# A change to a kernel

A Trainium2 kernel in raw Bass. Each change is traced through the code before it is run; then its result is given, and at the end why.

## The inputs

From the reference program:

~~~python
kernel_name = 'mk_recurrent_d2_jaxref_r8_4292d5'
~~~

The reference program's inputs, by name, type and shape:

~~~text
L0_attn_q: float32 [8, 512, 128]
L0_attn_W_query: float32 [16, 128, 8]
L0_attn_W_key: float32 [16, 128, 8]
L0_attn_W_val: float32 [16, 128, 8]
L0_attn_W_out: float32 [16, 8, 128]
L0_ffn_norm_w: float32 [128]
L0_ffn_w_macro: float32 [4, 128]
L0_ffn_w_micro: float32 [4, 2, 128]
L0_ffn_w1: float32 [8, 256, 128]
L0_ffn_w2: float32 [8, 128, 256]
L1_attn_random_phases: float32 [128]
L1_attn_W_mag: float32 [128, 128]
L1_attn_b_mag: float32 [128]
L1_attn_W_q: float32 [128, 128]
L1_attn_b_q: float32 [128]
L1_attn_ln_g: float32 [512]
L1_attn_ln_b: float32 [512]
L1_attn_W1: float32 [256, 512]
L1_attn_b1: float32 [256]
L1_attn_W2: float32 [128, 256]
L1_attn_b2: float32 [128]
L1_ffn_router_w: float32 [8, 128]
L1_ffn_w1: float32 [128, 1024]
L1_ffn_w2: float32 [1024, 128]
~~~

## The kernel

This version passes the check below. Parts that the changes do not touch are left out, as marked.

~~~python
from contextlib import ExitStack
import numpy as np
import concourse.bass as bass
from concourse import mybir
F32 = mybir.dt.float32
F32R = mybir.dt.float32r
BF16 = mybir.dt.bfloat16
ALU = mybir.AluOpType
ACT = mybir.ActivationFunctionType
AX = mybir.AxisListType
P = 128
B, S, D = 8, 512, 128
NT = S // P
H, HD = 16, 8
HJ = H // 2
PIECES = 3
# ... lines 17 to 22 left out
E0, F0 = 8, 256
C0 = E0 * F0 // P
LOOPS = 2
GROUPS = 4
E1 = 8
G1 = 2 * D
CTX = 4
# ... lines 30 to 33 left out
MAG = 2.5
# ... lines 35 to 43 left out
def build(nc, x, first, second, w1, w2, v1, v2, rows, out):
    ctx = ExitStack()
    with ctx:
# ... lines 47 to 52 left out
        def f_(name):
            return c_first[:, columns(FIRST, name)]
        def g_(name):
            return c_second[:, columns(SECOND, name)]
        ident, wq, wk, wv, wr = f_("ident"), f_("wq"), f_("wk"), f_("wv"), f_("wr")
        lower = f_("lower")
        wo, w_mag, w_q, wr1 = g_("wo"), g_("w_mag"), g_("w_q"), g_("wr1")
# ... lines 60 to 63 left out
        w2_sb, v2_sb = sb("w2_sb", [P, C0, D]), sb("v2_sb", [P, E1, D])
# ... lines 65 to 67 left out
        ones_row = sb("ones_row", [P, S])
        mean_col = sb("mean_col", [P, 1])
        half_pi = sb("half_pi", [P, 1])
        tiny = sb("tiny", [P, 1])
        b_mag_half = sb("b_mag_half", [P, 1])
        minus_half = sb("minus_half", [P, NT])
        euler = sb("euler", [P, NT * E1])
        phi, cos_phi, sin_phi = sb("phi", [P, S]), sb("cos_phi", [P, S]), sb("sin_phi", [P, S])
        w1g = sb("w1g", [P, CTX, G1 + 1])
        b1_all, b2_all = sb("b1_all", [P, G1]), sb("b2_all", [P, D])
        x_next, xin = sb("x_next", [P, NT, D]), sb("xin", [P, NT, D])
        z = sb("z", [P, NT, D])
        zs = sb("zs", [P, NT, D])
        bn6, mv, rstd = sb("bn6", [P, NT, 6]), sb("mv", [P, NT, 2]), sb("rstd", [P, NT])
        bn6_n, mv_n, rstd_n = sb("bn6_n", [P, NT, 6]), sb("mv_n", [P, NT, 2]), sb("rstd_n", [P, NT])
        ssq = sb("ssq", [P, NT])
        xT = sb("xT", [P, S])
        nT = sb("nT", [P, S])
        x_hi, x_lo = sb("x_hi", [P, S], F32R), sb("x_lo", [P, S], F32R)
        parts = sb("parts", [P, 2, PIECES, S], BF16)
        rest = sb("rest", [P, 2, S])
        q_st, k_st = sb("q_st", [P, 2, HJ, S], BF16), sb("k_st", [P, HJ, S], BF16)
        v_aug = sb("v_aug", [P, NT * H, 32])
        hid = sb("hid", [P, C0, S])
        part_y = sb("part_y", [P, 2, NT, D])
        smax = sb("smax", [P, NT, H])
        mrest = sb("mrest", [P, NT, HJ])
        mp = sb("mp", [P, NT, PIECES * HJ], BF16)
        mpt = sb("mpt", [PIECES * HJ, S], BF16)
        probs = sb("probs", [P, 2, 4, S])
        o_sb = sb("o_sb", [P, S])
        oden = sb("oden", [P, NT * 4, 1])
        on = sb("on", [P, NT, 4, 32])
        hT = sb("hT", [P, S])
        gate = sb("gate", [P, NT, D])
# ... lines 103 to 111 left out
        cw = sb("cw", [P, NT, E0])
        wsum = sb("wsum", [P, NT])
        gw, first_wins = sb("gw", [P, NT, GROUPS]), sb("first_wins", [P, NT, GROUPS])
        tg, wgt, turns, phq = (probs[:, 0, n, :] for n in range(4))
        ph_abs, cq, sq, wc = (probs[:, 1, n, :] for n in range(4))
        ga = probs[:, 0, 0:2, :].rearrange("p a (t g) -> p (a t) g", t=2)
        gT = probs[:, 0, 2:4, :]
        mem = sb("mem", [P, 2, S])
        mem_r, mem_i = mem[:, 0, :], mem[:, 1, :]
        ctxt, squares = hid[:, 8:12, :], hid[:, 12:15, :]
        ws, acc, inv = sb("ws", [P, S]), sb("acc", [P, S]), sb("inv", [P, S])
# ... lines 123 to 125 left out
        scr = [nc.dram_tensor(f"scr_{n}", [PIECES, 2, HD * HJ, S], BF16).ap() for n in "qk"]
        scr_m = nc.dram_tensor("scr_m", [2, PIECES * HJ, S], BF16).ap()
        zeros = nc.dram_tensor("zeros", [PIECES, HJ, S], BF16).ap()
        ps_s = psum("ps_s", [P, 4, S])
        ps_u = psum("ps_u", [P, 2, S])
        ps_y = psum("ps_y", [P, S])
        ps_m = psum("ps_m", [P, S])
        ps_u16 = ps_u[:, 0, :].bitcast(BF16)
        y_bank = (ps_y, ps_m)
        def sem(name):
            return ctx.enter_context(nc.semaphore(name))
        first_in, second_in, v_in = sem("first_in"), sem("second_in"), sem("v_in")
        w_in = sem("w_in")
        x_in, stored, zeroed = sem("x_in"), sem("stored"), sem("zeroed")
        set_up = sem("set_up")
        set_pool, set_pe, set_act = sem("set_pool"), sem("set_pe"), sem("set_act")
        met = sem("met")
        go = {n: sem(f"go_{n}") for n in ("pe", "act", "dve", "pool")}
        body = {}
# ... lines 145 to 152 stand in the diff
            body[name] = sem(name)
# ... lines 154 to 159 stand in the diff
        after = {}
        for n in range(UNITS):
            r_ = n % ROUND_UNITS
# ... lines 163 to 166 left out
        def _(e):
            def stack(in_body):
                for which in range(2):
                    e.wait_ge(w.parts_ok, which + 1)
                    e.dma_start(scr[which].rearrange("a h r n -> (h r) a n"), parts[:, which, :, :]
                                ).then_inc(w.scr_out, 16)
                if in_body:
                    e.wait_ge(w.s2_ps, 2 * 4 * NT)
                e.wait_ge(w.scr_out, 32)
                for which in range(2):
                    for half in range(2):
                        dst = k_st if which else q_st[:, half]
                        for pattern in (STACK_K if which else STACK_Q):
                            row, first_part, step, n = pattern
                            src = scr[which][first_part:first_part + 1 + step * (n - 1), half]
                            src = src.rearrange("c (k j) n -> k c (j n)", j=HJ)
                            if n > 1 and step == 0:
                                src = src.to_broadcast([HD, n, HJ * S])
# ... lines 185 to 187 left out
                for half in range(2):
                    e.dma_start(q_st[64 * half + ROWS:64 * half + ROWS + PIECES, half], zeros
                                ).then_inc(w.stack_in, 16)
            def shift(r):
                e.wait_ge(w.mpt_ok, r + 1)
                e.dma_start(scr_m[r], mpt[:, :]).then_inc(w.m_out, 16)
                e.wait_ge(w.m_out, 16 * (r + 1))
                src = scr_m[r].rearrange("(p g h a) n -> p g h a n", g=2, h=2, a=2)
                for half in range(2):
                    at = 64 * half + ROWS
                    for g in range(2):
                        e.dma_start(q_st[at:at + PIECES, half, 4 * r + 2 * g:4 * r + 2 * g + 2, :], src[:, g, half]
                                    ).then_inc(w.shift_ok, 16)
# ... lines 201 to 208 left out
            e.dma_start(hid[:, 0:4, :], w1.rearrange("p (a n) -> p a n", a=4)).then_inc(w_in, 16)
            e.dma_start(c_second[:, :], second).then_inc(second_in, 16)
            e.dma_start(rows_sb[:, :], rows).then_inc(second_in, 16)
            e.dma_start(hid[:, 4:6, :], v1.rearrange("p (a n) -> p a n", a=2)).then_inc(w_in, 16)
            e.wait_ge(set_pool, 1)
            e.dma_start(zeros, q_st[64:64 + PIECES, 0]).then_inc(zeroed, 16)
            e.wait_ge(zeroed, 16)
            stack(False)
            e.dma_start(w2_sb[:, :, :], w2.rearrange("p (c d) -> p c d", c=C0)).then_inc(v_in, 16)
            e.dma_start(v2_sb[:, :, :], v2.rearrange("p (c d) -> p c d", c=E1)).then_inc(v_in, 16)
# ... lines 219 to 239 left out
        def _(e):
            def transposed(src, dst, idt, done):
                for t in range(NT):
                    i = e.transpose(dst(t), src(t), idt)
                i.then_inc(done, 1)
            def next_T(in_body):
                e.wait_ge(w.nz_ok, 1)
# ... lines 247 to 255 stand in the diff
                    i = e.matmul(ps_s[:, 2, t * P:(t + 1) * P], nT[:, t * P:(t + 1) * P], wv, start=True, stop=True)
                i.then_inc(w.qkv_ps, 1)
            def unit(n):
                if n >= 2:
                    e.wait_ge(w.max_ok, n - 1)
                half, j = ORDER[n // 2] // HJ, ORDER[n // 2] % HJ
                for a in range(2):
                    t = 2 * (n % 2) + a
                    i = e.matmul(ps_s[:, t, :], q_st[:, half, j, t * P:(t + 1) * P], k_st[:, j, :],
                                 start=True, stop=True)
                i.then_inc(w.s1_ps, 1)
            def shift_rows(r):
                e.wait_ge(w.mp_ok, r + 1)
                e.wait_ge(w.h_ok, C0 * (r + 1))
                transposed(lambda t: mp[:, t, :], lambda t: ps_u16[0:PIECES * HJ, t * P:(t + 1) * P],
                           ident_b[:, :], w.mpt_ps)
            def second_product(bank, n, ex, t, weights, per):
                for c in range(per):
# ... lines 274 to 284 stand in the diff
                i = e.matmul(ps_y[:, 0:G1], ones[:, :], w1g[:, c, 0:G1], start=c == 0, stop=c == CTX - 1)
            for c in range(CTX):
                e.matmul(ps_m[:, 0:G1], hid[:, 8, c * P:(c + 1) * P], w1m[:, c, :], start=c == 0, stop=False)
            e.matmul(ps_m[:, 0:G1], ones[0:1, :], rows_sb[:, 0:G1], start=False, stop=True)
            i = e.matmul(ps_m[:, G1:G1 + D], ones[0:1, :], rows_sb[:, G1:G1 + D], start=True, stop=True)
            i.then_inc(set_act, 1)
            e.wait_ge(v_in, 32)
# ... lines 292 to 300 stand in the diff
                                     start=True, stop=True)
                    i.then_inc(w.lg_ps, 1)
                    e.wait_ge(w.hi_ok, loop + 1)
                    for i_ in range(C0):
                        n = C0 * loop + i_
                        if n >= 2:
                            e.wait_ge(w.h_ok, n - 1)
                        if loop and i_ == 0:
                            e.wait_ge(w.mpt_ok, 1)
                        u, cols = ps_u[:, i_ % 2, :], slice(i_ * P, (i_ + 1) * P)
# ... lines 311 to 314 left out
                        e.matmul(u, w1_hi[:, cols], x_lo[:, :], start=False, stop=True).then_inc(w.u_ps, 1)
                        for m in after.get((loop, i_), ()):
                            unit(m)
                    for ex in range(E0):
                        e.wait_ge(w.h_ok, C0 * loop + 2 * ex + 2)
# ... lines 320 to 326 stand in the diff
                                for m in after.get((loop, C0 + 2 * ex + t // 2), ()):
                                    unit(m)
                    if loop == 0:
                        shift_rows(0)
                def heads(g):
                    return [(0, 2 * g), (0, 2 * g + 1), (1, 2 * g), (1, 2 * g + 1)]
                def scores(v, pair):
                    g, kt = v // NT, v % NT
                    if v == 0:
                        e.wait_ge(w.max_ok, UNITS - 1 + pair)
                        e.wait_ge(w.shift_ok, 64)
                    else:
                        e.wait_ge(w.p_ok, 2 * (v - 1) + pair + 1)
                    if g == 2 and kt == 0:
                        e.wait_ge(w.shift_ok, 128)
                    for a in range(2):
                        half, j = heads(g)[2 * pair + a]
                        i = e.matmul(ps_s[:, 2 * pair + a, :], k_st[:, j, kt * P:(kt + 1) * P], q_st[:, half, j, :],
                                     start=True, stop=True)
                    i.then_inc(w.s2_ps, 1)
                def values(v):
                    g, kt = v // NT, v % NT
                    e.wait_ge(w.p_ok, 2 * v + 2)
                    if kt == 0:
                        if g >= 2:
                            e.wait_ge(w.o_ok, g - 1)
                        else:
                            e.wait_ge(w.mpt_ok, 2)
                    for a, (half, j) in enumerate(heads(g)):
                        i = e.matmul(ps_u[32 * a:32 * a + 32, g % 2, :], v_aug[:, kt * H + HJ * half + j, :],
                                     probs[:, v % 2, a, :], start=kt == 0, stop=kt == NT - 1,
                                     tile_position=(0, 32 * a))
                    i.then_inc(w.pv_ps, 1)
                def back(g):
                    e.wait_ge(w.o_ok, g + 1)
# ... lines 362 to 368 stand in the diff
                scores(0, 1)
                shift_rows(1)
                for v in range(4 * NT):
                    if v + 1 < 4 * NT:
                        scores(v + 1, 0)
                        scores(v + 1, 1)
# ... lines 375 to 381 stand in the diff
                e.wait_ge(w.hT_ok, 1)
# ... lines 383 to 390 stand in the diff
                e.wait_ge(w.xT_ok, LOOPS + 1)
                e.wait_ge(w.o_ok, 4)
                for t in range(NT):
# ... lines 394 to 401 stand in the diff
                for i_ in range(E1):
                    if i_ == 2:
                        e.wait_ge(w.v_ok, 1)
                    if i_ >= 4:
                        e.wait_ge(w.r_ok, i_ - 3)
                    u, cols = ps_s[:, i_ % 4, :], slice(i_ * P, (i_ + 1) * P)
                    e.matmul(u, v1_hi[:, cols], x_hi[:, :], start=True, stop=False)
                    e.matmul(u, v1_lo[:, cols], x_hi[:, :], start=False, stop=False)
                    if i_ == 0:
# ... lines 411 to 437 stand in the diff
                e.wait_ge(w.tg_ok, 1)
                e.wait_ge(w.ph_ok, 1)
                for t in range(NT):
                    e.wait_ge(w.ge_ok, t + 1)
                    for c in range(2):
                        i = e.transpose(ps_u[:, c, t * P:(t + 1) * P], ga[:, t, c * P:(c + 1) * P], ident)
# ... lines 444 to 447 left out
                for t in range(NT):
                    for c in range(2):
                        i = e.matmul(ps_u[:, 0, t * P:(t + 1) * P], gT[:, c, t * P:(t + 1) * P], w2m[:, c, :],
                                     start=c == 0, stop=c == 1)
                i.then_inc(w.mlp_ps, 1)
                second_of(7)
                meet(e, "pe")
# ... lines 455 to 463 stand in the diff
            def next_second():
                for which in range(2):
# ... lines 466 to 475 stand in the diff
            a(sin_phi[:, :], ws[:, :], ACT.Sin)
            a(cos_phi[:, :], ph_abs, ACT.Sin, bias=half_pi[:, :], scale=-1.0)
            e.wait_ge(set_act, 1)
            e.copy(b1_all[:, :], ps_m[:, 0:G1])
            e.copy(b2_all[:, :], ps_m[:, G1:G1 + D])
            meet(e, "act")
            with e.Fori(0, B):
                for loop in range(LOOPS):
                    e.wait_ge(w.zT_ps, loop + 1)
                    a(xT[:, :], ps_m[:, :], ACT.Copy, scale=f_("norm_w")).then_inc(w.xT_ok, 1)
                    for i in range(C0):
                        if i == 4:
                            e.wait_ge(w.lt_in, loop + 1)
                            a(lt[:, :, :], ld[:, :, :], ACT.Tanh, scale=0.5).then_inc(w.lt_ok, 1)
# ... lines 490 to 507 stand in the diff
                    for pair in range(2):
# ... lines 509 to 544 stand in the diff
                        e.wait_ge(w.za_ok, base if ex < 3 else n - 2)
                    weighted(LOOPS, ex, part_y[:, n % 2] if ex else gate)
                    if ex == 3:
# ... lines 548 to 550 left out
                    if ex == 5:
                        e.wait_ge(w.gT_ps, 1)
                        e.copy(gT[:, :, :], ps_u[:, :, :]).then_inc(w.gT_ok, 1)
                e.wait_ge(w.sum_ok, 1)
                a(gate[:, :, :], gate[:, :, :], ACT.Silu).then_inc(w.gate_ok, 1)
                meet(e, "act")
        @block.gpsimd
        def _(e):
            count = [0]
            def link(ins):
                count[0] += 1
                ins.then_inc(w.pool, 1)
                e.wait_ge(w.pool, count[0])
            def power(dst, src, scale, eps, done):
                link(e.tensor_scalar(dst, src, scale, eps, ALU.mult, ALU.add))
# ... lines 566 to 575 left out
            with e.Fori(0, B):
                count[0] = 0
                e.tensor_copy(xin[:, :, :], x_next[:, :, :]).then_inc(w.x_used, 1)
                def accumulate(n, ex, dst, last_in):
                    e.wait_ge(w.yc_ok, n + 1)
                    link_in = e.tensor_tensor(dst[:, :, :], dst[:, :, :], part_y[:, n % 2], ALU.add)
                    link_in.then_inc(w.za_ok, 1)
                for loop in range(LOOPS):
# ... lines 584 to 595 stand in the diff
                e.wait_ge(w.xT_ok, LOOPS + 1)
                e.tensor_tensor(ctxt[:, 0, :], xT[:, :], cos_phi[:, :], ALU.mult).then_inc(w.c01_ok, 1)
                e.wait_ge(w.sg_in, 1)
# ... lines 599 to 611 stand in the diff
                        e.wait_ge(w.var_ok, 1)
                        power(rstd[:, :], var[:, :], 1.0, 1e-5, w.rstd_ok)
                    e.wait_ge(w.yc_ok, n + 1)
                    if ex > 1:
                        e.wait_ge(w.za_ok, n - 1)
                    e.tensor_tensor(gate[:, :, :], gate[:, :, :], part_y[:, n % 2], ALU.add).then_inc(w.za_ok, 1)
                meet(e, "pool")
        @block.vector
        def _(e):
# ... lines 621 to 625 left out
            tt, ts, stt = e.tensor_tensor, e.tensor_scalar, e.scalar_tensor_tensor
            count = [0]
            def link(ins):
                count[0] += 1
                ins.then_inc(w.dve, 1)
                e.wait_ge(w.dve, count[0])
            def reduce_turns(chain, x_, t_):
                chain(ts(t_, x_, float(1 / (2 * np.pi)), ROUND, ALU.mult, ALU.add))
                chain(ts(t_, t_, ROUND, None, ALU.subtract))
                chain(stt(x_, t_, -TWO_PI_A, x_, ALU.mult, ALU.add))
                chain(stt(x_, t_, -TWO_PI_B, x_, ALU.mult, ALU.add))
            def norm_stats(src, bn, m, done):
                for t in range(NT):
                    i = e.bn_stats(bn[:, t, :], src[:, t, :])
                link(i)
# ... lines 641 to 643 left out
            def norm_apply(src, dst, m, r, done):
                for t in range(NT):
                    i = ts(dst[:, t, :], src[:, t, :], m[:, t, 0:1], r[:, t:t + 1], ALU.subtract, ALU.mult)
                i.then_inc(done, 1)
            def sum_squares(done):
                for t in range(NT):
                    i = e.tensor_tensor_reduce(zs[:, t, :], z[:, t, :], z[:, t, :], 1.0, 0.0, ALU.mult,
                                               ALU.add, ssq[:, t:t + 1])
                i.then_inc(done, 1)
            def rms_apply(r, done):
                for t in range(NT):
                    i = ts(zs[:, t, :], z[:, t, :], r[:, t:t + 1], None, ALU.mult)
                i.then_inc(done, 1)
            def next_norms():
# ... lines 658 to 665 left out
                rms_apply(rstd_n, w.nzs_ok)
            def next_rest():
                for which in range(2):
                    e.wait_ge(w.part_ok, which + 1)
                    tt(rest[:, which, :], ps_s[:, which, :], parts[:, which, 0, :], ALU.subtract
                       ).then_inc(w.rest_ok, 1)
            def next_third():
                for which in range(2):
                    e.wait_ge(w.part_ok, which + 3)
                    tt(parts[:, which, 2, :], rest[:, which, :], parts[:, which, 1, :], ALU.subtract
                       ).then_inc(w.parts_ok, 1)
# ... lines 677 to 703 left out
            e.tensor_scalar(b_mag_half[:, :], f_("b_mag"), 0.5, None, ALU.mult).then_inc(set_pe, 1)
# ... lines 705 to 715 left out
            def split_x(n):
                e.wait_ge(w.xT_ok, n)
                e.tensor_copy(x_hi[:, :], xT[:, :]).then_inc(w.hi_ok, 1)
                e.wait_ge(w.hi_ok, n)
                tt(x_lo[:, :], xT[:, :], x_hi[:, :].bitcast(F32), ALU.subtract).then_inc(w.lo_ok, 1)
# ... lines 721 to 737 left out
            def router0_a(loop):
                e.wait_ge(w.lg_ps, loop + 1)
                e.tensor_copy(lg[:, :, :], ps_m[:, 0:NT * 12].rearrange("p (t x) -> p t x", t=NT)
# ... lines 741 to 744 left out
                link(e.tensor_reduce(lm[:, :, 1:5], pair, AX.X, ALU.max))
                tt(ld[:, :, 0:4], lg[:, :, 0:4], lm[:, :, 0:1].to_broadcast([P, NT, 4]), ALU.subtract)
                tt(ld[:, :, 4:12].rearrange("p t (g e) -> p t g e", e=2), pair,
                   lm[:, :, 1:5].unsqueeze(3).to_broadcast([P, NT, 4, 2]), ALU.subtract).then_inc(w.lt_in, 1)
            def router0_ranks(loop):
                pair = lg[:, :, 4:12].rearrange("p t (g e) -> p t g e", e=2)
                e.wait_ge(w.lg_ok, loop + 1)
                tt(first_wins[:, :, :], pair[:, :, :, 0], pair[:, :, :, 1], ALU.is_ge)
                rank_of(lg[:, :, 0:4], 4, low4.unsqueeze(1).to_broadcast([P, NT, 4, 4]))
            def router0_b(loop):
                e.wait_ge(w.lt_ok, loop + 1)
                link(ts(ld[:, :, :], lt[:, :, :], -1.0, 1.0, ALU.mult, ALU.add))
                link(e.reciprocal(ld[:, :, :], ld[:, :, :]))
                link(stt(le[:, :, :].rearrange("p t x -> p (t x)"), lt[:, :, :].rearrange("p t x -> p (t x)"), 1.0,
                         ld[:, :, :].rearrange("p t x -> p (t x)"), ALU.add, ALU.mult))
                pair = le[:, :, 4:12].rearrange("p t (g e) -> p t g e", e=2)
                e.tensor_reduce(lm[:, :, 0:1], le[:, :, 0:4], AX.X, ALU.add)
                e.tensor_reduce(lm[:, :, 1:5], pair, AX.X, ALU.add)
                link(stt(gw[:, :, :], rank[:, 0:NT * 4].rearrange("p (t i) -> p t i", t=NT), 1.5, le[:, :, 0:4],
                         ALU.is_lt, ALU.mult))
                link(e.tensor_reduce(wsum[:, :], gw[:, :, :], AX.X, ALU.add))
                ts(lm[:, :, 1:5], lm[:, :, 1:5], 1e-9, 1.0, ALU.mult, ALU.add)
                link(stt(wsum[:, :], lm[:, :, 0], 1e-9, wsum[:, :], ALU.mult, ALU.add))
                link(tt(lm[:, :, 1:5], lm[:, :, 1:5], bcast(wsum[:, :], 4), ALU.mult))
                link(e.reciprocal(lm[:, :, 1:5], lm[:, :, 1:5]))
                link(tt(gw[:, :, :], gw[:, :, :], lm[:, :, 1:5], ALU.mult))
                cwp = cw[:, :, :].rearrange("p t (g e) -> p t g e", e=2)
                link(tt(cwp[:, :, :, 0], first_wins[:, :, :], gw[:, :, :], ALU.mult))
                tt(cwp[:, :, :, 1], gw[:, :, :], cwp[:, :, :, 0], ALU.subtract).then_inc(w.cw_ok, 1)
            def max_of(n):
                e.wait_ge(w.s1_ps, n + 1)
                t = 2 * (n % 2)
                e.tensor_reduce(smax[:, t:t + 2, n // 2], ps_s[:, t:t + 2, :], AX.X, ALU.max).then_inc(w.max_ok, 1)
            def negated_maxima(r):
                e.wait_ge(w.max_ok, ROUND_UNITS * (r + 1))
                if r:
                    e.wait_ge(w.mpt_ps, r)
                sm = smax[:, :, HJ * r:HJ * (r + 1)]
                link(ts(mp[:, :, 0:HJ], sm, -1.0, None, ALU.mult))
                link(stt(mrest[:, :, :], sm, -1.0, mp[:, :, 0:HJ], ALU.mult, ALU.subtract))
                link(e.tensor_copy(mp[:, :, HJ:2 * HJ], mrest[:, :, :]))
                tt(mp[:, :, 2 * HJ:3 * HJ], mrest[:, :, :], mp[:, :, HJ:2 * HJ], ALU.subtract
                   ).then_inc(w.mp_ok, 1)
            with e.Fori(0, B):
                count[0] = 0
                for loop in range(LOOPS):
                    split_x(loop + 1)
                    router0_a(loop)
                    router0_ranks(loop)
                    first_unit = ROUND_UNITS * loop
                    max_of(first_unit)
# ... lines 796 to 815 stand in the diff
                        e.wait_ge(w.oN_ps, g)
                    e.tensor_copy(o_sb[:, :], ps_u[:, g % 2, :]).then_inc(w.o_ok, 1)
                    e.wait_ge(w.oN_ps, g + 1)
                    src = ps_m[:, :].rearrange("p (a k) -> p a k", k=32)
                    link(e.reciprocal(oden[:, :, :], src[:, :, HD:HD + 1]))
                    dst = on[:, :, g, :].rearrange("p t (a v) -> p t a v", v=HD)
                    tt(dst, ps_m[:, :].rearrange("p (t a k) -> p t a k", t=NT, k=32)[:, :, :, 0:HD],
# ... lines 823 to 833 stand in the diff
                e.wait_ge(w.x1_ok, 1)
                norm_stats(x1, bn6, mv, w.stats_ok)
                next_rest()
                e.wait_ge(w.rstd_ok, 2)
                norm_apply(x1, yn, mv, rstd, w.yn_ok)
                next_v()
                split_x(LOOPS + 1)
# ... lines 841 to 872 stand in the diff
                e.wait_ge(w.sq_ok, 3)
                link(tt(mem_i, mem_i, cq, ALU.mult))
                e.wait_ge(w.rot_in, 2)
                tt(ctxt[:, 2, :], wc, turns, ALU.add).then_inc(w.ri_ok, 1)
                tt(ctxt[:, 3, :], mem_i, ws[:, :], ALU.subtract).then_inc(w.ri_ok, 1)
                e.wait_ge(w.sg_ok, 1)
                link(ts(le[:, :, 0:E1], le[:, :, 0:E1], 1.0, None, ALU.add))
                link(e.reciprocal(lg[:, :, 0:E1], le[:, :, 0:E1]))
                rk = rank_of(lg[:, :, 0:E1], E1, low8.unsqueeze(1).to_broadcast([P, NT, E1, E1]))
                link(stt(cw[:, :, :], rk, 1.5, lg[:, :, 0:E1], ALU.is_lt, ALU.mult))
                link(e.tensor_reduce(wsum[:, :], cw[:, :, :], AX.X, ALU.add))
# ... lines 884 to 889 stand in the diff
                tt(var[:, :], stat[:, :, 1], var[:, :], ALU.subtract).then_inc(w.var_ok, 1)
                e.wait_ge(w.rstd_ok, 3)
                for t in range(NT):
                    stt(ga[:, t, :], ps_s[:, t, 0:G1], rstd[:, t:t + 1], b1_all[:, :], ALU.mult, ALU.add
                        ).then_inc(w.ga_ok, 1)
                e.wait_ge(stored, 16)
                e.nop().then_inc(stored, -16)
# ... lines 897 to 904 stand in the diff
                            gate[:, t, :], ALU.mult, ALU.add)
                i.then_inc(w.sum_ok, 1)
                e.wait_ge(w.gate_ok, 2)
                link(tt(of, of, gf, ALU.mult))
                tt(of, of, x1f, ALU.add).then_inc(w.out_ok, 1)
                meet(e, "dve")
_INPUTS = ("x", "first", "second", "w1", "w2", "v1", "v2", "rows")
def _layouts(i):
    a = {k: np.asarray(v) for k, v in i.items()}
    by_half = lambda v: v.reshape(2, HJ, D, HD).transpose(2, 0, 3, 1).reshape(D, D)
    column = lambda v: v.reshape(-1, P).T
    first = dict(
        ident=np.eye(P, dtype=np.float32),
# ... lines 918 to 920 left out
        wr=np.concatenate([a["L0_ffn_w_macro"], a["L0_ffn_w_micro"].reshape(E0, D)]).T,
# ... lines 922 to 924 left out
        b_q=column(a["L1_attn_b_q"]),
        ln_g=column(a["L1_attn_ln_g"]),
        ln_b=column(a["L1_attn_ln_b"]),
        pos=np.broadcast_to(np.arange(S, dtype=np.float32), (P, S)),
    )
    return a, first, column
def kernel(**inputs):
# ... lines 932 to 938 left out
    second = dict(
        wo=a["L0_attn_W_out"].reshape(2, 4, 2, HD, D).transpose(1, 0, 2, 3, 4).reshape(D, D),
        w_mag=a["L1_attn_W_mag"].T,
        w_q=a["L1_attn_W_q"].T,
        w2m=a["L1_attn_W2"].reshape(D, 2, P).transpose(2, 1, 0).reshape(P, G1),
        wr1=a["L1_ffn_router_w"].T,
        w1m=a["L1_attn_W1"].reshape(G1, CTX, P).transpose(2, 1, 0).reshape(P, CTX * G1),
    )
    arrays = dict(
# ... lines 948 to 950 left out
        w1=a["L0_ffn_w1"].reshape(E0 * F0, D).T,
        w2=a["L0_ffn_w2"].reshape(E0, D, 2, P).transpose(3, 0, 2, 1).reshape(P, C0 * D),
        v1=a["L1_ffn_w1"],
        v2=a["L1_ffn_w2"].reshape(E1, P, D).transpose(1, 0, 2).reshape(P, E1 * D),
# ... lines 955 to 965 left out
~~~

## The check

Each version is built for the chip and then run in the instruction-level simulator with its race detector on. The run must end, and the outputs must be finite and agree with the reference within bounds. A version can fail by a data race, a semaphore race, a deadlock, NaN or inf, wrong values, a read of memory that it has not written, or a refusal by the build. The simulator fills memory that was never written with NaN and refuses most reads of bytes that still belong to an earlier tile. The race detector takes semaphore waits and drains, with what follows from them, as order. Queue order serves between TensorE's matmuls and transposes, except in the row-tile case below; on another engine it does not order a compute instruction's write after an earlier compute instruction's read, whatever the distance. It also counts as data races, when nothing orders them, two engines on one PSUM bank and 32-partition quadrant, reads included; two matmuls from different row tiles of one tiling mode into one bank and quadrant; and two Pool instructions in which different Q7 cores both read or both write the same 16 partitions, the cores being counted from each operand's start partition. A wait on an engine's compute instruction covers its earlier compute instructions. Most reads of SBUF or PSUM bytes last written under another tensor's name are refused, padding included.

## Change 1, to the kernel above

~~~diff
--- before.py
+++ after.py
@@ -145,8 +145,8 @@
         for name in (
             "nstats_ok nrstd_ok nz_ok nssq_ok nzs_ok nzT_ps nT_ok qkv_ps part_ok rest_ok parts_ok v_ok "
             "scr_out stack_in x_used ssq_ok rstd_ok zs_ok z_ok zT_ps xT_ok hi_ok lo_ok lg_ps lg_ok lt_in lt_ok "
-            "cw_ok u_ps h_ok y_ps yc_ok za_ok s1_ps max_ok mp_ok mpt_ps mpt_ok m_out shift_ok s2_ps p_ok "
-            "pv_ps o_ok oN_ps on_ok onT_ps hT_ok att_ps gate_ok x1_ok stats_ok yn_ok ynb_ok mq_ps r_ok tg_ok ph_ok "
+            "cw_ok u_ps h_ok y_ps yc_ok za_ok zc_ok s1_ps max_ok mp_ok mpt_ps mpt_ok m_out shift_ok s2_ps p_ok "
+            "pv_ps o_ok oN_ps on_ok onT_ps hT_ok att_ps gate_ok x1_ok stats_ok yn_ok ynb_ok mq_ps r_ok b_ok tg_ok ph_ok "
             "sc_ok acc_ok inv_in mem_ok f_ps a_ok sg_in sg_ok c01_ok rot_in ri_ok sq_ok g_ps var_ok ga_ok "
             "ge_ok gT_ps gT_ok mlp_ps sum_ok out_ok dve pool"
         ).split():
@@ -154,6 +154,7 @@
         numbers = sorted(int(s.num) for s in body.values())
         assert numbers[-1] - numbers[0] == len(numbers) - 1
         w = type("W", (), body)
+        POOL_SQUARES = range(2, 6)
         UNITS = 2 * H
         ROUND_UNITS = UNITS // 2
         ORDER = [half * HJ + 2 * g + a for g in range(4) for half in range(2) for a in range(2)]
@@ -247,9 +248,10 @@
                 if in_body:
                     e.wait_ge(w.p_ok, 2 * 4 * NT)
                 transposed(lambda t: z[:, t, :], lambda t: ps_s[:, 3, t * P:(t + 1) * P], ident, w.nzT_ps)
-            def next_qk():
+            def next_q():
                 e.wait_ge(w.nT_ok, 1)
                 e.matmul(ps_s[:, 0, :], wq, nT[:, :], start=True, stop=True).then_inc(w.qkv_ps, 1)
+            def next_k():
                 e.matmul(ps_s[:, 1, :], wk, nT[:, :], start=True, stop=True).then_inc(w.qkv_ps, 1)
             def next_v():
                 for t in range(NT):
@@ -274,11 +276,12 @@
                     m = per * ex + c
                     i = e.matmul(bank[:, t * P:(t + 1) * P], hid[:, m, t * P:(t + 1) * P], weights[:, m, :],
                                  start=c == 0, stop=c == per - 1)
-                if t == NT - 1:
+                if t == NT - 1 or (n < LOOPS and ex == E0 - 1):
                     i.then_inc(w.y_ps, 1)
             e.wait_ge(first_in, 16)
             next_T(False)
-            next_qk()
+            next_q()
+            next_k()
             next_v()
             e.wait_ge(set_pe, 1)
             for c in range(CTX):
@@ -292,9 +295,11 @@
             meet(e, "pe")
             with e.Fori(0, B):
                 for loop in range(LOOPS):
-                    if loop:
-                        e.wait_ge(w.zs_ok, 1)
-                    transposed(lambda t: zs[:, t, :], lambda t: ps_m[:, t * P:(t + 1) * P], ident, w.zT_ps)
+                    for t in range(NT):
+                        if loop:
+                            e.wait_ge(w.zs_ok, t + 1)
+                        i = e.transpose(ps_m[:, t * P:(t + 1) * P], zs[:, t, :], ident)
+                    i.then_inc(w.zT_ps, 1)
                     e.wait_ge(w.xT_ok, loop + 1)
                     for t in range(NT):
                         i = e.matmul(ps_m[:, t * 12:(t + 1) * 12], xT[:, t * P:(t + 1) * P], wr,
@@ -320,7 +325,7 @@
                         if ex == 1:
                             e.wait_ge(w.lg_ok, loop + 1)
                         if ex >= 2:
-                            e.wait_ge(w.yc_ok, (E0 - 1) * loop + ex - 1)
+                            e.wait_ge(w.yc_ok, (E0 - 2) * loop + ex - 1)
                         for t in range(NT):
                             second_product(y_bank[ex % 2], loop, ex, t, w2_sb, 2)
                             if t % 2:
@@ -362,7 +367,7 @@
                     if g:
                         e.wait_ge(w.on_ok, g)
                     else:
-                        e.wait_ge(w.z_ok, LOOPS)
+                        e.wait_ge(w.z_ok, 2 * NT * LOOPS)
                     transposed(lambda t: o_sb[:, t * P:(t + 1) * P], lambda t: ps_m[:, t * P:(t + 1) * P],
                                ident, w.oN_ps)
                 scores(0, 0)
@@ -375,7 +380,9 @@
                     values(v)
                     if v % NT == 1 and v > NT:
                         back(v // NT - 1)
+                next_T(True)
                 back(3)
+                next_q()
                 e.wait_ge(w.on_ok, 4)
                 transposed(lambda t: on[:, t, :, :].rearrange("p g k -> p (g k)"),
                            lambda t: ps_m[:, t * P:(t + 1) * P], ident, w.onT_ps)
@@ -383,8 +390,7 @@
                 for t in range(NT):
                     i = e.matmul(ps_y[:, t * P:(t + 1) * P], hT[:, t * P:(t + 1) * P], wo, start=True, stop=True)
                 i.then_inc(w.att_ps, 1)
-                next_T(True)
-                next_qk()
+                next_k()
                 next_v()
                 e.wait_ge(w.yn_ok, 1)
                 transposed(lambda t: yn[:, t, :], lambda t: ps_m[:, t * P:(t + 1) * P], ident, w.zT_ps)
@@ -394,8 +400,8 @@
                     i = e.matmul(ps_m[:, t * E1:(t + 1) * E1], xT[:, t * P:(t + 1) * P], wr1,
                                  start=True, stop=True)
                 i.then_inc(w.lg_ps, 1)
-                e.matmul(ps_u[:, 0, :], w_q, xT[:, :], start=True, stop=True).then_inc(w.mq_ps, 1)
-                e.matmul(ps_u[:, 1, :], w_mag, xT[:, :], start=True, stop=True).then_inc(w.mq_ps, 1)
+                e.matmul(ps_u[:, 0, :], w_mag, xT[:, :], start=True, stop=True).then_inc(w.mq_ps, 1)
+                e.matmul(ps_u[:, 1, :], w_q, xT[:, :], start=True, stop=True).then_inc(w.mq_ps, 1)
                 e.wait_ge(w.hi_ok, LOOPS + 1)
                 e.wait_ge(w.rest_ok, 2)
                 e.wait_ge(w.part_ok, 2)
@@ -411,27 +417,35 @@
                         e.wait_ge(w.lo_ok, LOOPS + 1)
                     e.matmul(u, v1_hi[:, cols], x_lo[:, :], start=False, stop=True).then_inc(w.f_ps, 1)
                 def second_of(ex):
-                    e.wait_ge(w.a_ok, ex + 1)
+                    if ex in POOL_SQUARES:
+                        e.wait_ge(w.b_ok, ex - POOL_SQUARES[0] + 1)
+                    else:
+                        e.wait_ge(w.a_ok, ex + 1 if ex < POOL_SQUARES[0] else ex + 1 - len(POOL_SQUARES))
                     if ex == 0:
                         e.wait_ge(w.x1_ok, 1)
                     if ex == 1:
                         e.wait_ge(w.sg_in, 1)
                     if ex >= 2:
-                        e.wait_ge(w.yc_ok, (E0 - 1) * LOOPS + ex - 1)
+                        e.wait_ge(w.yc_ok, (E0 - 2) * LOOPS + ex - 1)
                     for t in range(NT):
                         second_product(y_bank[ex % 2], LOOPS, ex, t, v2_sb, 1)
                 second_of(0)
                 second_of(1)
+                e.wait_ge(w.r_ok, E1)
+                e.wait_ge(w.c01_ok, 2)
+                for t in range(NT):
+                    for c in range(2):
+                        e.matmul(ps_s[:, t, 0:G1 + 1], ctxt[:, c, t * P:(t + 1) * P], w1g[:, c, :],
+                                 start=c == 0, stop=False)
                 e.wait_ge(w.sq_ok, 3)
-                e.wait_ge(w.r_ok, E1)
                 e.wait_ge(w.ri_ok, 2)
                 for t in range(NT):
+                    for c in range(2, CTX):
+                        e.matmul(ps_s[:, t, 0:G1 + 1], ctxt[:, c, t * P:(t + 1) * P], w1g[:, c, :],
+                                 start=False, stop=c == CTX - 1)
                     for c in range(3):
                         i = e.matmul(ps_s[:, t, G1 + 1:G1 + 2], squares[:, c, t * P:(t + 1) * P],
                                      mean_col[:, :], start=c == 0, stop=c == 2)
-                    for c in range(CTX):
-                        i = e.matmul(ps_s[:, t, 0:G1 + 1], ctxt[:, c, t * P:(t + 1) * P], w1g[:, c, :],
-                                     start=c == 0, stop=c == CTX - 1)
                 i.then_inc(w.g_ps, 1)
                 for ex in range(2, 5):
                     second_of(ex)
@@ -455,9 +469,10 @@
         @block.scalar
         def _(e):
             a = e.activation
-            def next_first():
+            def next_T():
                 e.wait_ge(w.nzT_ps, 1)
                 e.copy(nT[:, :], ps_s[:, 3, :]).then_inc(w.nT_ok, 1)
+            def next_first():
                 for which in range(2):
                     e.wait_ge(w.qkv_ps, which + 1)
                     e.copy(parts[:, which, 0, :], ps_s[:, which, :]).then_inc(w.part_ok, 1)
@@ -466,10 +481,11 @@
                     e.wait_ge(w.rest_ok, which + 1)
                     e.copy(parts[:, which, 1, :], rest[:, which, :]).then_inc(w.part_ok, 1)
             def weighted(n, ex, dst):
-                e.wait_ge(w.y_ps, E0 * n + ex + 1)
+                e.wait_ge(w.y_ps, (E0 - 1 + NT) * n + ex + 1)
                 for t in range(NT):
                     i = a(dst[:, t, :], y_bank[ex % 2][:, t * P:(t + 1) * P], ACT.Copy, scale=cw[:, t, ex:ex + 1])
                 i.then_inc(w.yc_ok, 1)
+            next_T()
             next_first()
             next_second()
             e.wait_ge(set_up, 8)
@@ -490,18 +506,14 @@
                         e.wait_ge(w.u_ps, C0 * loop + i + 1)
                         a(hid[:, i, :], ps_u[:, i % 2, :], ACT.Silu).then_inc(w.h_ok, 1)
                     e.wait_ge(w.cw_ok, loop + 1)
-                    for ex in range(E0 - 1):
-                        n = (E0 - 1) * loop + ex
+                    for ex in range(E0 - 2):
+                        n = (E0 - 2) * loop + ex
                         if n >= 2:
                             e.wait_ge(w.za_ok, n - 1)
                         weighted(loop, ex, part_y[:, n % 2])
-                    if loop == LOOPS - 1:
-                        e.wait_ge(w.z_ok, LOOPS)
-                        a(gate[:, :, :], z[:, :, :], ACT.Silu).then_inc(w.gate_ok, 1)
-                    e.wait_ge(w.mpt_ps, loop + 1)
-                    if loop:
-                        e.wait_ge(w.m_out, 16)
-                    e.copy(mpt[:, :], ps_u16[0:PIECES * HJ, 0:S]).then_inc(w.mpt_ok, 1)
+                    if loop == 0:
+                        e.wait_ge(w.mpt_ps, 1)
+                        e.copy(mpt[:, :], ps_u16[0:PIECES * HJ, 0:S]).then_inc(w.mpt_ok, 1)
                 for v in range(4 * NT):
                     if v >= 2:
                         e.wait_ge(w.pv_ps, v - 1)
@@ -509,36 +521,36 @@
                         e.wait_ge(w.s2_ps, 2 * v + pair + 1)
                         a(probs[:, v % 2, 2 * pair:2 * pair + 2, :], ps_s[:, 2 * pair:2 * pair + 2, :], ACT.Exp,
                           scale=float(HD) ** -0.5).then_inc(w.p_ok, 1)
+                next_T()
                 e.wait_ge(w.onT_ps, 1)
                 e.copy(hT[:, :], ps_m[:, :]).then_inc(w.hT_ok, 1)
+                e.wait_ge(w.zc_ok, 1)
+                a(gate[:, :, :], gate[:, :, :], ACT.Silu).then_inc(w.gate_ok, 1)
                 next_first()
                 e.wait_ge(w.zT_ps, LOOPS + 1)
                 e.copy(xT[:, :], ps_m[:, :]).then_inc(w.xT_ok, 1)
                 next_second()
-                e.wait_ge(w.mq_ps, 2)
-                a(tg, ps_u[:, 1, :], ACT.Tanh, bias=b_mag_half[:, :], scale=0.5).then_inc(w.tg_ok, 1)
-                a(squares[:, 2, :], xT[:, :], ACT.Square).then_inc(w.sq_ok, 1)
+                e.wait_ge(w.mq_ps, 1)
+                a(tg, ps_u[:, 0, :], ACT.Tanh, bias=b_mag_half[:, :], scale=0.5).then_inc(w.tg_ok, 1)
                 def relu(i):
                     e.wait_ge(w.f_ps, i + 1)
                     a(hid[:, i, :], ps_s[:, i % 4, :], ACT.Relu).then_inc(w.r_ok, 1)
-                for i in range(4):
+                e.wait_ge(w.acc_ok, 1)
+                a(acc[:, :], acc[:, :], ACT.Sqrt, bias=tiny[:, :], scale=MAG).then_inc(w.inv_in, 1)
+                for i in range(6):
                     relu(i)
                 e.wait_ge(w.ph_ok, 2)
                 a(sq, phq, ACT.Sin).then_inc(w.sc_ok, 1)
                 a(cq, ph_abs, ACT.Sin, bias=half_pi[:, :], scale=-1.0).then_inc(w.sc_ok, 1)
-                e.wait_ge(w.acc_ok, 1)
-                a(acc[:, :], acc[:, :], ACT.Sqrt, bias=tiny[:, :], scale=MAG).then_inc(w.inv_in, 1)
-                for i in range(4, E1):
+                for i in range(6, E1):
                     relu(i)
-                    e.wait_ge(w.r_ok, i + 1)
-                    e.wait_ge(w.a_ok, i)
-                    a(hid[:, i, :], hid[:, i, :], ACT.Square).then_inc(w.a_ok, 1)
+                a(squares[:, 2, :], xT[:, :], ACT.Square).then_inc(w.sq_ok, 1)
                 for c in range(2):
                     e.wait_ge(w.mem_ok, c + 1)
                     a(squares[:, c, :], mem[:, c, :], ACT.Square).then_inc(w.sq_ok, 1)
                 e.wait_ge(w.cw_ok, LOOPS + 1)
                 e.wait_ge(w.x1_ok, 1)
-                base = (E0 - 1) * LOOPS
+                base = (E0 - 2) * LOOPS
                 for ex in range(E1 - 1):
                     n = base + ex
                     if ex:
@@ -584,12 +596,14 @@
                     if loop:
                         e.wait_ge(w.ssq_ok, 1)
                         power(rstd[:, :], ssq[:, :], 1.0 / D, 1e-6, w.rstd_ok)
-                        e.wait_ge(w.zs_ok, 1)
-                    for ex in range(E0 - 1):
-                        n = (E0 - 1) * loop + ex
+                        e.wait_ge(w.zs_ok, NT)
+                    for ex in range(E0 - 2):
+                        n = (E0 - 2) * loop + ex
                         if ex:
                             e.wait_ge(w.za_ok, n)
                         accumulate(n, ex, z, n)
+                e.wait_ge(w.z_ok, 2 * NT * LOOPS)
+                e.tensor_copy(gate[:, :, :], z[:, :, :]).then_inc(w.zc_ok, 1)
                 next_norms()
                 e.wait_ge(w.stats_ok, 1)
                 power(rstd[:, :], mv[:, :, 1], 1.0, 1e-5, w.rstd_ok)
@@ -599,13 +613,23 @@
                 e.tensor_tensor(le[:, :, 0:E1], euler[:, :].rearrange("p (t x) -> p t x", t=NT),
                                 ld[:, :, 0:E1], ALU.pow).then_inc(w.sg_ok, 1)
                 e.tensor_tensor(ctxt[:, 1, :], xT[:, :], sin_phi[:, :], ALU.mult).then_inc(w.c01_ok, 1)
+                for which in range(2):
+                    e.wait_ge(w.part_ok, which + 3)
+                    e.tensor_tensor(parts[:, which, 2, :], rest[:, which, :], parts[:, which, 1, :], ALU.subtract
+                                    ).then_inc(w.parts_ok, 1)
                 e.tensor_tensor(yn[:, :, :], yn[:, :, :], b2_all[:, :].unsqueeze(1).to_broadcast([P, NT, D]), ALU.add
                                 ).then_inc(w.ynb_ok, 1)
+                for i in POOL_SQUARES[:2]:
+                    e.wait_ge(w.r_ok, i + 1)
+                    e.tensor_tensor(hid[:, i, :], hid[:, i, :], hid[:, i, :], ALU.mult).then_inc(w.b_ok, 1)
                 e.wait_ge(w.mem_ok, 1)
                 e.wait_ge(w.sc_ok, 2)
                 e.tensor_tensor(wc, mem_r, cq, ALU.mult).then_inc(w.rot_in, 1)
                 e.tensor_tensor(ws[:, :], mem_r, sq, ALU.mult).then_inc(w.rot_in, 1)
-                base = (E0 - 1) * LOOPS
+                for i in POOL_SQUARES[2:]:
+                    e.wait_ge(w.r_ok, i + 1)
+                    e.tensor_tensor(hid[:, i, :], hid[:, i, :], hid[:, i, :], ALU.mult).then_inc(w.b_ok, 1)
+                base = (E0 - 2) * LOOPS
                 for ex in range(1, E1 - 1):
                     n = base + ex
                     if ex == 2:
@@ -796,20 +820,28 @@
                     router0_b(loop)
                     for n in range(first_unit + 1, first_unit + ROUND_UNITS):
                         max_of(n)
-                    e.wait_ge(w.y_ps, E0 * (loop + 1))
-                    e.wait_ge(w.za_ok, (E0 - 1) * (loop + 1))
+                    if loop:
+                        negated_maxima(loop)
+                        e.wait_ge(w.mpt_ps, 2)
+                        e.wait_ge(w.m_out, 16)
+                        e.tensor_copy(mpt[:, :], ps_u16[0:PIECES * HJ, 0:S]).then_inc(w.mpt_ok, 1)
+                    e.wait_ge(w.za_ok, (E0 - 2) * (loop + 1))
                     e.wait_ge(w.cw_ok, loop + 1)
-                    for t in range(NT):
-                        i = stt(z[:, t, :], y_bank[(E0 - 1) % 2][:, t * P:(t + 1) * P], cw[:, t, E0 - 1:E0], z[:, t, :],
-                                ALU.mult, ALU.add)
-                    i.then_inc(w.z_ok, 1)
-                    e.wait_ge(w.z_ok, loop + 1)
+                    for ex in range(E0 - 2, E0):
+                        for t in range(NT):
+                            if ex == E0 - 2 and t == 0:
+                                e.wait_ge(w.y_ps, (E0 - 1 + NT) * loop + ex + 1)
+                            if ex == E0 - 1:
+                                e.wait_ge(w.y_ps, (E0 - 1 + NT) * loop + ex + 1 + t)
+                            stt(z[:, t, :], y_bank[ex % 2][:, t * P:(t + 1) * P], cw[:, t, ex:ex + 1], z[:, t, :],
+                                ALU.mult, ALU.add).then_inc(w.z_ok, 1)
+                    e.wait_ge(w.z_ok, 2 * NT * (loop + 1))
                     if loop == 0:
                         sum_squares(w.ssq_ok)
-                    negated_maxima(loop)
-                    if loop == 0:
+                        negated_maxima(loop)
                         e.wait_ge(w.rstd_ok, 1)
-                        rms_apply(rstd, w.zs_ok)
+                        for t in range(NT):
+                            ts(zs[:, t, :], z[:, t, :], rstd[:, t:t + 1], None, ALU.mult).then_inc(w.zs_ok, 1)
                 for g in range(4):
                     e.wait_ge(w.pv_ps, NT * (g + 1))
                     if g:
@@ -823,11 +855,12 @@
                        oden[:, :, 0].rearrange("p (t a) -> p t a", t=NT).unsqueeze(3).to_broadcast([P, NT, 4, HD]),
                        ALU.mult).then_inc(w.on_ok, 1)
                     if g == 0:
-                        e.wait_ge(w.gate_ok, 1)
+                        e.wait_ge(w.zc_ok, 1)
                         next_norms()
                 flat = lambda v: v[:, :, :].rearrange("p t d -> p (t d)")
                 x1f, xf, ynf, of, gf = flat(x1), flat(xin), flat(yn), flat(outb), flat(gate)
                 e.wait_ge(w.att_ps, 1)
+                e.wait_ge(w.gate_ok, 1)
                 e.wait_ge(w.x_used, 1)
                 link(tt(x1f, ps_y[:, :], gf, ALU.mult))
                 tt(x1f, x1f, xf, ALU.add).then_inc(w.x1_ok, 1)
@@ -841,32 +874,29 @@
                 e.wait_ge(w.lg_ps, LOOPS + 1)
                 ts(ld[:, :, 0:E1], ps_m[:, 0:NT * E1].rearrange("p (t x) -> p t x", t=NT), -1.0, None, ALU.mult
                    ).then_inc(w.sg_in, 1)
-                next_third()
-                e.wait_ge(w.mq_ps, 1)
-                stt(phq, ps_u[:, 0, :], f_("b_q"), phi[:, :], ALU.add, ALU.add).then_inc(w.ph_ok, 1)
+                e.wait_ge(w.tg_ok, 1)
+                e.tensor_tensor_scan(acc[:, :], tg, ones_row[:, :], 0.0, ALU.add, ALU.add
+                                     ).then_inc(w.acc_ok, 1)
+                link(stt(wgt, tg, 1.0, xT[:, :], ALU.add, ALU.mult))
+                tt(wc, wgt, cos_phi[:, :], ALU.mult)
+                link(tt(ws[:, :], wgt, sin_phi[:, :], ALU.mult))
+                e.wait_ge(w.mq_ps, 2)
+                stt(phq, ps_u[:, 1, :], f_("b_q"), phi[:, :], ALU.add, ALU.add).then_inc(w.ph_ok, 1)
                 e.wait_ge(w.ph_ok, 1)
                 reduce_turns(link, phq, turns)
                 stt(ph_abs, phq, -1.0, phq, ALU.mult, ALU.max)
                 ts(phq, phq, PI_BELOW, -PI_BELOW, ALU.min, ALU.max).then_inc(w.ph_ok, 1)
-                e.wait_ge(w.tg_ok, 1)
-                e.tensor_tensor_scan(acc[:, :], tg, ones_row[:, :], 0.0, ALU.add, ALU.add
-                                     ).then_inc(w.acc_ok, 1)
                 def squared(i):
                     e.wait_ge(w.r_ok, i + 1)
                     tt(hid[:, i, :], hid[:, i, :], hid[:, i, :], ALU.mult).then_inc(w.a_ok, 1)
-                squared(0)
-                squared(1)
-                link(stt(wgt, tg, 1.0, xT[:, :], ALU.add, ALU.mult))
-                tt(wc, wgt, cos_phi[:, :], ALU.mult)
-                link(tt(ws[:, :], wgt, sin_phi[:, :], ALU.mult))
-                squared(2)
-                squared(3)
                 e.tensor_tensor_scan(mem_r, ones_row[:, :], wc, 0.0, ALU.mult, ALU.add)
                 link(e.tensor_tensor_scan(mem_i, ones_row[:, :], ws[:, :], 0.0, ALU.mult, ALU.add))
                 e.wait_ge(w.inv_in, 1)
                 link(e.reciprocal(inv[:, :], acc[:, :]))
                 stt(mem_r, mem_r, MAG, inv[:, :], ALU.mult, ALU.mult).then_inc(w.mem_ok, 1)
                 stt(mem_i, mem_i, MAG, inv[:, :], ALU.mult, ALU.mult).then_inc(w.mem_ok, 1)
+                squared(0)
+                squared(1)
                 e.wait_ge(w.sc_ok, 2)
                 e.wait_ge(w.mem_ok, 2)
                 tt(turns, mem_i, sq, ALU.mult)
@@ -884,6 +914,8 @@
                 link(ts(wsum[:, :], wsum[:, :], 1e-20, None, ALU.add))
                 link(e.reciprocal(wsum[:, :], wsum[:, :]))
                 tt(cw[:, :, :], cw[:, :, :], bcast(wsum[:, :], E1), ALU.mult).then_inc(w.cw_ok, 1)
+                squared(6)
+                squared(7)
                 e.wait_ge(w.g_ps, 1)
                 link(e.tensor_copy(stat[:, :, :], ps_s[:, :, G1:G1 + 2]))
                 link(tt(var[:, :], stat[:, :, 0], stat[:, :, 0], ALU.mult))
@@ -897,8 +929,8 @@
                 e.wait_ge(w.mlp_ps, 1)
                 e.wait_ge(w.ynb_ok, 1)
                 link(tt(of, ps_u[:, 0, :], ynf, ALU.add))
-                e.wait_ge(w.y_ps, E0 * LOOPS + E1)
-                e.wait_ge(w.za_ok, (E0 - 1) * LOOPS + E1 - 2)
+                e.wait_ge(w.y_ps, (E0 - 1 + NT) * LOOPS + E1)
+                e.wait_ge(w.za_ok, (E0 - 2) * LOOPS + E1 - 2)
                 e.wait_ge(w.cw_ok, LOOPS + 1)
                 for t in range(NT):
                     i = stt(gate[:, t, :], y_bank[(E1 - 1) % 2][:, t * P:(t + 1) * P], cw[:, t, E1 - 1:E1],
~~~

### Trace

1. Hunks in order.
- Semaphore list gains `zc_ok` and `b_ok`; `POOL_SQUARES = range(2, 6)`.
- `next_qk` becomes `next_q` and `next_k` (`ps_s` banks 0 and 1).
- `second_product` increments `y_ps` for every t when `n < LOOPS and ex == E0 - 1`.
- The zT transposes wait on `zs_ok` per t. The constants on `yc_ok` move from 7 to 6 per loop.
- `back` waits `z_ok` 2*NT*LOOPS. `next_T(True)` and `next_q` move up.
- `w_mag` and `w_q` swap banks of `ps_u`.
- `second_of` uses `b_ok` for 2..5. The ctxt matmuls in `ps_s` are split.
- ACT: `next_T` is separated, `weighted` uses 11 per loop, six experts remain, and the second mpt copy leaves. The gate Silu, acc Sqrt, relus and Squares are reordered.
- Pool: six accumulates per loop, a copy of z to gate, the third parts, and squares 2..5.
- DVE: mpt copy in loop 1, experts 6 and 7 folded into z, zs per t, tg and scan ahead of phq, squares 0, 1, 6 and 7.

2. Counts of `y_ps`. Loop 0: experts 0..6 give 1..7, and expert 7 gives 8, 9, 10, 11. Loop 1: 12..18, then 19..22. `weighted` waits `(E0 - 1 + NT) * n + ex + 1`: 1 for the first, 12 for loop 1's first, 23 for LOOPS' first. With n = LOOPS the extra increments are off, so expert 7 ends at 30, which the tail waits on as 22 + 8. The counts agree.

3. Counts of `yc_ok` and `za_ok`. ACT makes 6 per loop. PE for ex=2, loop=1 waits 6+1 = 7, which is expert 0 of loop 1, the last reader of `ps_y`. For ex=7 it waits 6+6 = 12, expert 5 on `ps_m`. For ex=0 of loop 1, `ps_y` was last read by DVE for expert 6. The PE has waited `zs_ok` 4 by then, which follows those reads. Pool makes 6 `za_ok` per loop, and DVE waits 6 and 12. Good.

4. Does loop 1 deadlock at `e.wait_ge(w.mpt_ps, 2)`? DVE has issued `negated_maxima(1)`. PE runs `scores(0, 0)` and `scores(0, 1)`, needing `max_ok` 31 and 32 and `shift_ok` 64 from loop 0. It then runs `shift_rows(1)` with `mp_ok` 2 and `h_ok` 32. None of these needs `z_ok`. The first `back` wants `z_ok` 16, which DVE reaches: 8 increments per loop. `values(0)` waits `mpt_ok` 2, so the DVE read of `ps_u16` precedes the new `ps_u` writes. No cycle.

5. The fold of experts 6 and 7 into z. Expert 6 uses `y_bank[0]` = `ps_y`; expert 7 uses `y_bank[1]` = `ps_m`. `ps_m` is `[P, S]`, 512 fp32, one whole bank. In loop 0 DVE reads `ps_m[:, 0:128]` after `y_ps` >= 8, the count that the t=0 matmuls give. PE goes on to write `ps_m[:, 128:256]` for t=1, over all 128 partitions, with nothing waited for from that read. Columns differ, but bank and all quadrants are the same. The Trainium skill's PSUM page says a TensorE write against a VectorE read collides there even at disjoint columns. Does any other wait close it?

6. Candidates. `za_ok` 6 follows expert 5 only. `cw_ok` is older. The `y_ps` waits are 8, 9, 10 and 11, each covering only its own t. `max_of(15)` waits `s1_ps` 16. If the last unit of the round is issued after expert 7's t=3, that wait would cover all four slices. The placement stands in left-out lines 163 to 166. There are 32 slots per loop and 16 units, so the printed lines do not place the last one. Loop 1 is closed regardless: `mpt_ps` 2 comes from `shift_rows(1)`, issued after every expert, and covers them. Loop 0 calls `negated_maxima` only after the fold and has no such wait. The bank conflict is therefore open in loop 0 on the printed lines.

7. A second matter in the same lines: z itself. Expert 6 runs `stt(z[:, t, :], ..., z[:, t, :], ALU.mult, ALU.add).then_inc(w.z_ok, 1)` for t=0..3. Then expert 7's t=0 reads `z[:, 0, :]` and rewrites it. The only wait between is on `y_ps`, a PE count. Does PE's expert 7 depend on expert 6's stt? It waits `yc_ok` for ACT's expert 5, which waits for nothing that follows expert 6's stt, so no. The wait on `z_ok` comes after all eight. Thus a VectorE read-after-write and write-after-write pair, four instructions apart, has only queue order. The vector page says the pipeline flush does not make a same-engine read-after-write safe, though it measured that one intervening op removed the stale read. This distance gives right values, probably, but no semaphore order. It holds in both loops.

8. zs per t. Four `ts` writes increment `zs_ok` 1..4; PE transposes slice t after t+1. The `ps_m` reads by DVE came earlier and `z_ok` 8 was waited for. `sum_squares` wrote zs before; `rstd_ok` follows `ssq_ok`, so that is ordered.

9. Gate. Pool waits `z_ok` 16 and copies z. ACT waits `zc_ok`, then Silu. DVE `next_norms` waits `zc_ok` before rewriting z. x1 waits `gate_ok` 1. Closed.

10. Moved PE work. `next_T(True)` waits `p_ok` 32, so `ps_s` is free of exp reads. `nz_ok` comes from DVE at g=0, before `back(3)` is needed. ACT's `next_T` comes before hT, and PE's `next_q` comes before onT. No cycle.

11. Tail. tg reads `ps_u` bank 0 and phq reads bank 1. The early ctxt matmuls wait `r_ok` 8, so the relu reads of `ps_s` are over. Columns 0..256 close with stop before the squares' start on column 257, so the cleared bits hurt no open group. `a_ok` gives 1, 2 for experts 0 and 1 and 3, 4 for 6 and 7; `second_of(6)` waits 7-4 = 3. `b_ok` 1..4 serves 2..5. The Pool squares touch SBUF only. Pool's `wc` write waits `mem_ok` 1, after both scans.

12. Weighing. No count error and no cycle was found, and the values should come out right. Two orders are missing in the fold: the PE write to `ps_m` beside the DVE read in loop 0, and the same-engine reuse of z between experts 6 and 7. The first fails unless the unseen unit placement covers it; the second depends on how far queue order serves the detector. The forecast is a data race, met in the first loop.

Verdict before the run: it fails with a data race (chance of passing: 25 in 100).

### Result

The version failed with a data race.

~~~text
PsumBankConflict: PSUM bank conflict (core 0): DVE READ(ps_m) and the earlier PE WRITE(ps_m) both use PSUM bank 7, partitions 0-31, and nothing orders them: the earlier instruction is PE instruction #172 and engine DVE is only synchronized with PE instructions through #168.
Prior Instruction I-389 :  PE Matmult out=[dt.float32@ps_m_set+384:[[512, 128], [1, 128]]] in=[dt.float32@w2_sb_set+1920:[[2048, 128], [1, 128]], dt.float32@hid_set+8064:[[8192, 128], [1, 128]]] start_tensor_calc=False stop_tensor_calc=True tile_size=(128, 128) tile_position=(0, 0)  update:S[y_ps]++1
Current Instruction I-1659 : DVE TensorScalarPtr wait:S[y_ps]>=8 out=[dt.float32@z_set:[[512, 128], [1, 128]]] in=[dt.float32@ps_m_set:[[512, 128], [1, 128]], dt.float32@cw_set+7:[[32, 128], [1, 1]], dt.float32@z_set:[[512, 128], [1, 128]]] op0=AluOpType.mult reverse0=False op1=AluOpType.add reverse1=False apply_transpose=False is_tensor_scalar_addr=False is_scalar_tensor_tensor=True is_tensor_tensor_scan=False negate_second_output=False  update:S[z_ok]++1
~~~

## Trying a fix

Steps 5 and 6 found this: I-1659 reads `ps_m` slice t=0 at `y_ps` >= 8 while PE #172 (I-389) writes columns 384 on, slice t=3; DVE covers PE only through #168. Expert 7's wait must count all four slices. Step 7's unordered reuse of `z` needs a `z_ok` wait.

~~~diff
--- before.py
+++ after.py
@@ -832,6 +832,7 @@
                             if ex == E0 - 2 and t == 0:
                                 e.wait_ge(w.y_ps, (E0 - 1 + NT) * loop + ex + 1)
-                            if ex == E0 - 1:
-                                e.wait_ge(w.y_ps, (E0 - 1 + NT) * loop + ex + 1 + t)
+                            if ex == E0 - 1 and t == 0:
+                                e.wait_ge(w.z_ok, 2 * NT * loop + NT)
+                                e.wait_ge(w.y_ps, (E0 - 1 + NT) * (loop + 1))
                             stt(z[:, t, :], y_bank[ex % 2][:, t * P:(t + 1) * P], cw[:, t, ex:ex + 1], z[:, t, :],
                                 ALU.mult, ALU.add).then_inc(w.z_ok, 1)
~~~

Expert 7's fold now waits for `y_ps` 11 in loop 0 and 22 in loop 1, the counts of its last PE slice, so no PE write to `ps_m` remains beside the reads. `z_ok` 4 and 12 are expert 6's fourth increments, already issued by DVE, so neither wait can deadlock. PE reaches 11 without `z_ok`. The remaining risk is a second fault in the moved tail or in left-out lines, which the first one hid. Chance of passing: 82 in 100.

The patched version passed the check.

The patched version passed, which bears out the bank conflict as the fault; it was not run on a chip. Waiting for `y_ps` 11 in loop 0 cures it; in loop 1 the wait for `mpt_ps` 2 already covered the four slices, so 22 adds no order there. Given up is the per-slice start of expert 7's fold; the increments at its t=0 to 2 remain, though no wait uses them singly. Restoring the increment at `t == NT - 1` only, with its counts, would also serve. The `z_ok` wait was not tested alone.

## Why change 1 failed

The check's printed rule decides: two engines on one PSUM bank and quadrant need an order, whichever columns they touch. Before the change `y_ps` rose only at `t == NT - 1` and DVE waited for `E0 * (loop + 1)`, so every slice was written before the fold read one.

A chip would be harmed if the accesses overlap in time: the Trainium skill's PSUM page measures a TensorE write against a VectorE read there as `PSUM_COLLISION` with wrong read data.

The trace in hindsight. The forecast was right, and step 5 decided it. Step 6 left open whether a unit's wait covers the slices, resting on left-out lines. The result settles that it does not cover t=3. Being synchronized through #168, four before t=3's last matmul, likely means that one unit stood between t=1 and t=2, seen through `max_of`, so the t=1 write was likely covered. Step 6 also says that each of the `y_ps` waits 8 to 11 covers only its own t; each covers the earlier slices too, but no later one. Step 7's doubt, expert 7 reusing `z` with no wait on expert 6, was not settled by the failing run, which stopped at the first instruction that reuses `z` and reported only the bank conflict. The patched version closes it with `e.wait_ge(w.z_ok, 2 * NT * loop + NT)`; whether the checker would have objected without that line was not run.

To carry over. When a change moves a semaphore increment from the last slice of a PSUM bank to each slice, check whether the producer still writes later slices of that bank and quadrant while the consumer reads, since disjoint columns do not help.
